# A change to a kernel

A Trainium2 kernel in raw Bass. Each change is traced through the code before it is run; then its result is given, and at the end why.

## The inputs

From the reference program:

~~~python
kernel_name = 'mk_flamingo_gated_d1_seqx_r4_1e13eb'
~~~

The reference program's inputs, by name, type and shape:

~~~text
x: float32 [2, 1024, 256]
ctx_1024: float32 [2, 77, 256]
g_xattn: float32 [1]
g_ffn: float32 [1]
L0_xattn_Wq: float32 [256, 512]
L0_xattn_Wk: float32 [256, 512]
L0_xattn_Wv: float32 [256, 512]
L0_xattn_Wo: float32 [512, 256]
L0_xattn_bo: float32 [256]
L0_ffn_w1: float32 [1024, 256]
L0_ffn_b1: float32 [1024]
L0_ffn_w2: float32 [256, 1024]
L0_ffn_b2: float32 [256]
~~~

## The kernel

This version passes the check below. Parts that the changes do not touch are left out, as marked.

~~~python
from contextlib import ExitStack
import concourse.bass as bass
from concourse import mybir
ALU = mybir.AluOpType
ACT = mybir.ActivationFunctionType
AX = mybir.AxisListType
F32 = mybir.dt.float32
BF16 = mybir.dt.bfloat16
F32R = mybir.dt.float32r
I8 = mybir.dt.int8
P = 128
B, N, D = 2, 1024, 256
M = 77
H, HD = 8, 64
INNER = H * HD
F = 1024
DK = D // P
PAIRS = H // 2
HALF = H // 2 * M
HM = H * M
MP = 2 * M
MW = 80
HMP = H * MW
MC = HMP // P
FC = F // P
TB = N // P
TILES = B * TB
TP = TILES // 2
SCALE = float(HD) ** -0.5
EPS = 1e-5
AQ, WQ = 16.0, 64.0
WARM = 6
FIRST_OF = tuple(range(0, TILES, 2))
BIAS_IN = {TILES - 5: (TILES - 9, TILES - 8), TILES - 4: (TILES - 7, TILES - 6), TILES - 3: (TILES - 5, TILES - 4),
           TILES - 2: (TILES - 3,), TILES - 1: (TILES - 2,)}
K_LAST = TILES - 4
HEAD0 = 1
WIN = 32
FLANK = WIN // 2
WINDOWS = HMP // 2 // WIN
EVEN = ((0, 0), (1, 0), (2, 0), (3, 1)), ((4, 1), (5, 2), (2, 1), (7, 2)), ((8, 3), (9, 3), (6, 2), (7, 3))
ODD = ((2, 0), (3, 1), (0, 0), (1, 0)), ((2, 1), (7, 2), (4, 1), (5, 2)), ((6, 2), (7, 3), (8, 3), (9, 3))
assert HEAD0 + M <= MW and HMP % P == 0 and 2 * MW == 5 * WIN and P == 4 * WIN
PARTS = ((0, 0), (0, 1), (1, 0))
def flamingo_kernel(nc, x, ctx_in, g_xattn, g_ffn, wq, wk, wv, wo, bo, w1, b1, w2, b2, out):
    x_v = x.rearrange("b (p t) d -> p b t d", p=P)
    out_v = out.rearrange("b (p t) d -> p b t d", p=P)
    with ExitStack() as stack:
        def sb(name, shape, dt=F32):
            return stack.enter_context(nc.sbuf_tensor(name, shape, dt))
        def ps(name, shape):
            return stack.enter_context(nc.psum_tensor(name, shape, F32))
        def sem(name):
            return stack.enter_context(nc.semaphore(name))
        x_sb = sb("x_sb", [P, TILES, D])
        ctx_sb = sb("ctx_sb", [M, B, D])
        wq_sb = sb("wq_sb", [P, DK, INNER])
        wk_sb = sb("wk_sb", [P, DK, INNER])
        wv_sb = sb("wv_sb", [P, DK, INNER])
        wo_sb = sb("wo_sb", [P, PAIRS, D])
# ... lines 61 to 80 left out
        w1T = sb("w1T", [P, DK, F], BF16)
        w2T = sb("w2T", [P, FC, D], BF16)
        b1q = sb("b1q", [P, FC], I8)
        b1z = sb("b1z", [P, FC])
        b2q = sb("b2q", [P, D], I8)
        b2_gated = sb("b2_gated", [P, D])
        tg = sb("tg", [P, 2])
        st1 = sb("st1", [P, TILES, 6])
        mv1 = sb("mv1", [P, TILES, 2])
        ve1 = sb("ve1", [P, TILES])
        rstd1 = sb("rstd1", [P, TILES])
        xn = sb("xn", [P, 2, D])
        xT = sb("xT", [P, 2, 2, DK, P], F32R)
        mx = sb("mx", [P, 2, H])
        probs = sb("probs", [P, 2, HMP])
        den = sb("den", [P, 2, H])
        rden = sb("rden", [P, 2, H])
        pT = sb("pT", [P, 2, 2, HMP], F32R)
        st2 = sb("st2", [P, 2, 6])
        mv2 = sb("mv2", [P, 2, 2])
        ve2 = sb("ve2", [P, 2, 1])
        rstd2 = sb("rstd2", [P, 2, 1])
        nm2 = sb("nm2", [P, 2, 1])
        yq = sb("yq", [P, 2, D], I8)
        x2T = sb("x2T", [P, TP, DK, 2, P], BF16)
        hid_q = sb("hid_q", [P, 4, 512], I8)
        hid = sb("hid", [P, TP, FC, 2, P], BF16)
        sc_ps = ps("sc_ps", [P, 2, 512])
        tr_ps = ps("tr_ps", [P, 1024])
        h_ps = ps("h_ps", [P, 2, 512])
        of_ps = ps("of_ps", [P, 2, 512])
        pT_ps = tr_ps[:, 0:HMP]
        xT_ps = tr_ps[:, HMP:HMP + D]
        attn_ps = of_ps[:, 0, 0:D]
        yT_ps = of_ps[:, 0, D:D + P // 2]
        ffn_ps = of_ps[:, 1, 0:D]
        wT_ps = of_ps[:, 1, :]
        tr_banks = tr_ps[:, :].rearrange("p (a m) -> p a m", a=2)
        sc_v = sc_ps[:, :, 0:HALF].rearrange("p a (h m) -> p a h m", m=M)
        yT_last = {T: sc_ps[:, T % 2, 0:P // 2] for T in range(TILES - 4, TILES)}
        ffn_last = {TILES - 5: of_ps[:, 0, 0:D], TILES - 4: tr_ps[:, 0:D], TILES - 3: tr_ps[:, 512:512 + D],
                    TILES - 2: sc_ps[:, 0, 0:D], TILES - 1: sc_ps[:, 1, 0:D]}
        def yT_of(T):
            return yT_last[T] if T in yT_last else yT_ps
        def ffn_of(T):
            return ffn_last[T] if T in ffn_last else ffn_ps
        def values_of(j):
            return vz[:, :, 2 * j:2 * j + 2, FLANK + HEAD0:FLANK + HEAD0 + M].rearrange("p b c m -> p c b m")
        def probs_v(T):
            return probs[:, T % 2, :].rearrange("p (h m) -> p h m", m=MW)[:, :, HEAD0:HEAD0 + M]
        k_banks = tr_banks, sc_ps
        q_banks = of_ps[:, 0, 0:D], of_ps[:, 1, 0:D], h_ps[:, 0, 0:D], h_ps[:, 1, 0:D]
        v_banks = of_ps[:, 1, 0:2 * MP], tr_ps[:, 0:2 * MP]
        def values_psum(j):
            return v_banks[j].rearrange("p (c b m) -> p c b m", c=2, b=B)
        a_banks = {(0, 0): of_ps, (1, 0): sc_ps, (0, 1): tr_banks, (1, 1): h_ps}
        def a_psum_of(c, half, b):
            return a_banks[c, half][:, :, 0:2 * MP].rearrange("p q (j b m) -> p q j b m", j=2, b=B)[:, :, :, b, :]
        def a_part(a, half):
            return a.rearrange("p (q j m) -> p q j m", q=2, m=M)[:, :, 2 * half:2 * half + 2, :]
        a_units = ((0, 0), (1, 0), (0, 1), (1, 1))
        def u_of(b, n, part):
            first, end = ((0, 2), (3, 5), (2, 3))[n]
            return u_sb[:, part, MC * b + first:MC * b + end, :].rearrange("p c n -> p (c n)")
        u_banks = {(0, 0): h_ps[:, 0, :], (0, 1): h_ps[:, 1, :], (0, 2): ffn_ps,
                   (1, 0): h_ps[:, 0, :], (1, 1): h_ps[:, 1, :], (1, 2): ffn_ps}
# ... lines 147 to 153 left out
            "zeroed", "ident_set", "consts", "vz_zero", "pad_set"))
        ctxT_psum, ctxT_ready = sem("ctxT_psum"), sem("ctxT_ready")
        k_psum, k01_ready, k23_ready = sem("k_psum"), sem("k01_ready"), sem("k23_ready")
        wqT_psum, wqT_even, wqT_odd = sem("wqT_psum"), sem("wqT_even"), sem("wqT_odd")
        a_psum, a_high, a_ready = sem("a_psum"), sem("a_high"), sem("a_ready")
        a1_copied, a1_high, a1_low = sem("a1_copied"), sem("a1_high"), sem("a1_low")
        u_copied, u_low_pool = sem("u_copied"), sem("u_low_pool")
        v_psum, v01_ready, v23_ready = sem("v_psum"), sem("v01_ready"), sem("v23_ready")
        u_psum, u_high, u_ready = sem("u_psum"), sem("u_high"), sem("u_ready")
        tg_ready, bo_high, bo_low, bo_rows = sem("tg_ready"), sem("bo_high"), sem("bo_low"), sem("bo_rows")
        w1_rounded, w2_rounded, wT_psum, w1T_ready, w2T_ready = (sem(n) for n in (
            "w1_rounded", "w2_rounded", "wT_psum", "w1T_ready", "w2T_ready"))
        b1_step, b1_ready, b2_step, b2_ready = sem("b1_step"), sem("b1_ready"), sem("b2_step"), sem("b2_ready")
        st1_done, mv1_ready, ve1_ready, rstd1_ready = (sem(n) for n in (
            "st1_done", "mv1_ready", "ve1_ready", "rstd1_ready"))
        xn_first, xn_ready, xT_psum, xT_high, xT_ready = sem("xn_first"), sem("xn_ready"), sem("xT_psum"), sem("xT_high"), sem("xT_ready")
        scores_ready, max_ready, centered, exp_done = sem("scores_ready"), sem("max_ready"), sem("centered"), sem("exp_done")
        den_ready, rden_ready, probs_ready = sem("den_ready"), sem("rden_ready"), sem("probs_ready")
        pT_psum, pT_high, pT_low = sem("pT_psum"), sem("pT_high"), sem("pT_low")
        attn_psum, x1_ready = sem("attn_psum"), sem("x1_ready")
        st2_done, mv2_ready, ve2_ready, rstd2_ready = (sem(n) for n in (
            "st2_done", "mv2_ready", "ve2_ready", "rstd2_ready"))
        ve2_dve = sem("ve2_dve")
        yq_ready, yT_psum, x2T_ready = sem("yq_ready"), sem("yT_psum"), sem("x2T_ready")
        hid_psum, hid_rounded, hid_ready = sem("hid_psum"), sem("hid_rounded"), sem("hid_ready")
        hid_rounded_dve, hid_ready_dve = sem("hid_rounded_dve"), sem("hid_ready_dve")
        bias_added = sem("bias_added")
        ffn_psum, result_ready, stored = sem("ffn_psum"), sem("result_ready"), sem("stored")
        block = stack.enter_context(nc.Block())
        def live(T):
            return 0 <= T < TILES
        @block.sync
        def _(sp):
            sp.dma_start(ctx_sb[:, 0, :], ctx_in[0, :, :]).then_inc(ctx_in_sb, 16)
            sp.dma_start(wk_sb[:, 0, :], wk[0:P, :]).then_inc(wk_in[0], 16)
            sp.dma_start(wq_sb[:, :, :], wq.rearrange("(c p) n -> p c n", p=P)).then_inc(wq_in, 16)
            sp.dma_start(x_sb[:, 0:2, :], x_v[:, 0, 0:2, :]).then_inc(x_in[0], 16)
            sp.dma_start(wv_sb[:, :, :], wv.rearrange("(c p) n -> p c n", p=P)).then_inc(wv_in, 16)
            sp.dma_start(x_sb[:, 2:4, :], x_v[:, 0, 2:4, :]).then_inc(x_in[1], 16)
            sp.dma_start(x_sb[:, 4:6, :], x_v[:, 0, 4:6, :]).then_inc(x_in[2], 16)
            sp.dma_start(wo_sb[:, :, :], wo.rearrange("(c p) n -> p c n", p=P)).then_inc(wo_in, 16)
            sp.dma_start(bo_sb[:, :], bo.rearrange("(a n) -> a n", a=1)).then_inc(bo_in, 16)
            sp.dma_start(g_sb[:, 0:1], g_xattn.rearrange("(a n) -> a n", a=1).to_broadcast([P, 1])).then_inc(g_in, 16)
            sp.dma_start(g_sb[:, 1:2], g_ffn.rearrange("(a n) -> a n", a=1).to_broadcast([P, 1])).then_inc(g_in, 16)
            sp.dma_start(w1_sb[:, :, :].rearrange("p (q e) d -> p q e d", e=2),
                         w1.rearrange("(q p e) d -> p q e d", p=P, e=2)).then_inc(w1_in, 16)
            sp.dma_start(x_sb[:, 6:8, :], x_v[:, 0, 6:8, :]).then_inc(x_in[3], 16)
            sp.dma_start(b1_sb[:, :].rearrange("p (q e) -> p q e", e=2),
                         b1.rearrange("(q p e) -> p q e", p=P, e=2)).then_inc(b1_in, 16)
            sp.dma_start(b2_sb[:, :], b2.rearrange("(a n) -> a n", a=1).to_broadcast([P, D])).then_inc(b2_in, 16)
            sp.dma_start(x_sb[:, 8:16, :], x_v[:, 1, :, :]).then_inc(x_in[4], 16)
            sp.dma_start(w2_sb[:, :, :], w2.rearrange("(c p) n -> p c n", p=P)).then_inc(w2_in, 16)
            for p in range(TP - 1):
                b, t = 2 * p // TB, 2 * p % TB
                sp.wait_ge(result_ready, 2 * p + 2)
                sp.dma_start(out_v[:, b, t:t + 2, :], x_sb[:, 2 * p:2 * p + 2, :]).then_inc(stored, 16)
            for T in range(TILES - 2, TILES):
                sp.wait_ge(result_ready, T + 1)
                sp.dma_start(out_v[:, T // TB, T % TB, :], x_sb[:, T, :]).then_inc(stored, 16)
            sp.wait_ge(stored, 16 * (TP + 1))
        @block.gpsimd
        def _(pool):
            nc.gpsimd.memset(ident[:, :], 0.0).then_inc(zeroed, 1)
            pool.wait_ge(zeroed, 1)
            nc.gpsimd.affine_select(out=ident[:, :], in_=ident[:, :], compare_op=ALU.not_equal, fill=1.0, base=0,
                                    pattern=[[-1, P]], channel_multiplier=1).then_inc(ident_set, 1)
            pool.wait_ge(ident_set, 1)
            nc.gpsimd.tensor_copy(ident_b[:, :], ident[:, :]).then_inc(consts, 1)
            nc.gpsimd.memset(mhalf[:, :], -0.5).then_inc(consts, 1)
            def rstd_first(first, end):
                t = slice(first, end)
                pool.wait_ge(mv1_ready, end)
                if first == 0:
                    pool.wait_ge(consts, 2)
                nc.gpsimd.tensor_scalar(ve1[:, t], mv1[:, t, 1], EPS, 1.0, ALU.add, ALU.mult).then_inc(ve1_ready, 1)
                pool.wait_ge(ve1_ready, len([T for T in FIRST_OF if T <= first]))
                nc.gpsimd.tensor_tensor(rstd1[:, t], ve1[:, t], mhalf[:, 0:end - first], ALU.pow).then_inc(rstd1_ready, end - first)
            def softmax_scale(T):
                pool.wait_ge(rden_ready, T + 1)
                nc.gpsimd.tensor_tensor(probs_v(T), probs_v(T), rden[:, T % 2, :].unsqueeze(2).to_broadcast([P, H, M]),
                                        ALU.mult).then_inc(probs_ready, 1)
            def normalise_second(T):
                i = T % 2
                if T == TILES - 1:
                    pool.wait_ge(ve2_dve, 2)
                else:
                    pool.wait_ge(mv2_ready, T + 1)
                    variance_second(T)
                nc.gpsimd.tensor_tensor(rstd2[:, i, :], ve2[:, i, :], mhalf[:, 0:1], ALU.pow).then_inc(rstd2_ready, 1)
                if T + 2 == TILES - 1:
                    softmax_scale(T + 2)
                pool.wait_ge(rstd2_ready, T + 1)
                if T >= 2:
                    pool.wait_ge(yT_psum, T - 1)
                nc.gpsimd.tensor_scalar(yq[:, i, :], x_sb[:, T, :], nm2[:, i, 0:1], rstd2[:, i, 0:1],
                                        ALU.add, ALU.mult).then_inc(yq_ready, 1)
            def variance_second(T):
                i = T % 2
                nc.gpsimd.tensor_scalar(ve2[:, i, :], mv2[:, i, 1:2], EPS, 1.0 / (AQ * AQ), ALU.add, ALU.mult).then_inc(ve2_ready, 1)
                nc.gpsimd.tensor_scalar(nm2[:, i, :], mv2[:, i, 0:1], -1.0, 1.0, ALU.mult, ALU.mult).then_inc(ve2_ready, 1)
                pool.wait_ge(ve2_ready, 2 * T + 2)
            def a1_parts(c):
                pool.wait_ge(a1_copied, 3 + c)
                nc.gpsimd.tensor_copy(a_sb[:, 0, 1, c, :], a1_whole[:, c, :]).then_inc(a1_high, 1)
                pool.wait_ge(a1_high, c + 1)
                nc.gpsimd.tensor_tensor(a_sb[:, 1, 1, c, :], a1_whole[:, c, :], a_sb[:, 0, 1, c, :].bitcast(F32),
                                        ALU.subtract).then_inc(a1_low, 1)
            def u_low(b, n):
                pool.wait_ge(u_high, 3 * b + n + 1)
                pool.wait_ge(u_copied, 1 if b == 0 else 2 + n)
                nc.gpsimd.tensor_tensor(u_of(b, n, 1), u_whole[:, n, :], u_of(b, n, 0).bitcast(F32),
                                        ALU.subtract).then_inc(u_low_pool, 1)
            def bias_parts():
                pool.wait_ge(bo_in, 16)
                nc.gpsimd.tensor_copy(bo_parts[:, 0, :], bo_sb[:, :]).then_inc(bo_high, 1)
                pool.wait_ge(bo_high, 1)
                nc.gpsimd.tensor_tensor(bo_parts[:, 1, :], bo_sb[:, :], bo_parts[:, 0, :].bitcast(F32),
                                        ALU.subtract).then_inc(bo_low, 1)
            def bias_rows(b):
                if b == 0:
                    pool.wait_ge(bo_low, 1)
                    pool.wait_ge(u_ready, 1)
                else:
                    pool.wait_ge(u_low_pool, 2)
                nc.gpsimd.tensor_copy(u_sb[0:1, :, MC * b, :], bo_parts[:, :, :].bitcast(F32)).then_inc(bo_rows, 1)
            def hidden_widen(k, n):
                p, half = k // 2, k % 2
                pool.wait_ge(hid_rounded, 2 * k + 1 + n if k <= K_LAST else K_LAST + k + 2)
                c = 4 * half + 2 * n
                nc.gpsimd.tensor_copy(hid[:, p, c:c + 2, :, :].rearrange("p c i r -> p (c i r)"),
                                      hid_q[:, (2 * k + n) % 4, :]).then_inc(hid_ready, 1)
            def hidden_bias():
                pool.wait_ge(b1_in, 16)
                nc.gpsimd.tensor_scalar(b1q[:, :], b1_sb[:, :], WQ, 1.0, ALU.mult, ALU.mult).then_inc(b1_step, 1)
                pool.wait_ge(b1_step, 1)
                nc.gpsimd.tensor_scalar(b1z[:, :], b1q[:, :], AQ / WQ, 1.0, ALU.mult, ALU.mult).then_inc(b1_ready, 1)
            def output_bias():
                pool.wait_ge(b2_in, 16)
                nc.gpsimd.tensor_scalar(b2q[:, :], b2_sb[:, :], WQ, 1.0, ALU.mult, ALU.mult).then_inc(b2_step, 1)
                pool.wait_ge(b2_step, 1)
                pool.wait_ge(tg_ready, 1)
                nc.gpsimd.tensor_scalar(b2_gated[:, :], b2q[:, :], 1.0 / WQ, tg[:, 1:2], ALU.mult, ALU.mult).then_inc(b2_ready, 1)
            def add_bias(T):
                if T == 0:
                    pool.wait_ge(b2_ready, 1)
                pool.wait_ge(yq_ready, T + 1)
                nc.gpsimd.tensor_tensor(x_sb[:, T, :], x_sb[:, T, :], b2_gated[:, :], ALU.add).then_inc(bias_added, 1)
            rstd_first(0, 2)
            a1_parts(0)
            rstd_first(2, 4)
            bias_parts()
            softmax_scale(0)
            bias_rows(0)
            u_low(0, 1)
            hidden_bias()
            for s in range(TILES):
                if live(s - 1):
                    normalise_second(s - 1)
                if live(s + 2):
                    softmax_scale(s + 1)
                if s == 0:
                    a1_parts(1)
                if s % 2 == 1 and s < TILES - 4:
                    rstd_first(s + 3, s + 5)
                if s == 1:
                    output_bias()
                if s in (2, 3):
                    u_low(1, s - 2)
                if s == 6:
                    bias_rows(1)
                if s >= 4:
                    hidden_widen(s - 4, 0)
                    hidden_widen(s - 4, 1)
                for T in BIAS_IN.get(s, (s - 4,) if live(s - 4) else ()):
                    add_bias(T)
            normalise_second(TILES - 1)
            hidden_widen(K_LAST + 1, 0)
            add_bias(TILES - 1)
            hidden_widen(K_LAST + 2, 0)
            hidden_widen(K_LAST + 3, 0)
        @block.scalar
        def _(act):
            def xT_copy(T):
                act.wait_ge(xT_psum, T + 1)
                nc.scalar.copy(xT[:, T % 2, 0, :, :].rearrange("p c n -> p (c n)"), xT_ps).then_inc(xT_high, 1)
            def minus_centred(T):
                act.wait_ge(mv1_ready, T + 1)
                act.wait_ge(xT_psum, T - 1)
                nc.scalar.activation(xn[:, T % 2, :], x_sb[:, T, :], ACT.Identity, bias=mv1[:, T, 0:1],
                                     scale=-1.0).then_inc(xn_ready, 1)
            def exponentials(T):
                act.wait_ge(rstd1_ready, T + 1)
                act.wait_ge(centered, T + 1)
                nc.scalar.activation(probs_v(T), probs_v(T), ACT.Exp, scale=rstd1[:, T:T + 1]).then_inc(exp_done, 1)
            def a_copy(n):
                c, half = a_units[n]
                act.wait_ge(a_psum, n + 1)
                nc.scalar.copy(a_part(a_sb[:, 0, 0, c, :], half), a_psum_of(c, half, 0)).then_inc(a_high, 1)
            def a1_copy(n):
                c, half = a_units[n]
                act.wait_ge(a_psum, n + 1)
                if half == 1:
                    act.wait_ge(a_ready, n + 1)
                nc.scalar.copy(a_part(a1_whole[:, c, :], half), a_psum_of(c, half, 1)).then_inc(a1_copied, 1)
            def u_copy_whole(b, n):
                act.wait_ge(u_psum, 3 * b + n + 1)
                if (b, n) == (1, 1):
                    act.wait_ge(u_low_pool, 1)
                nc.scalar.copy(u_whole[:, n, :], u_banks[b, n]).then_inc(u_copied, 1)
            def u_copy(b, n):
                act.wait_ge(u_psum, 3 * b + n + 1)
                nc.scalar.copy(u_of(b, n, 0), u_banks[b, n]).then_inc(u_high, 1)
            def pT_copy(T):
                act.wait_ge(pT_psum, T + 1)
                nc.scalar.copy(pT[:, T % 2, 0, :], pT_ps).then_inc(pT_high, 1)
            def hidden_round(k, n):
                p, half = k // 2, k % 2
                act.wait_ge(hid_psum, 2 * k + n + 1)
                if k == K_LAST + 2:
                    act.wait_ge(hid_ready_dve, 1)
                elif k == K_LAST + 3:
                    act.wait_ge(hid_ready, 2 * K_LAST + 1)
                elif k >= 2:
                    act.wait_ge(hid_ready, 2 * k + n - 3)
                for c in range(2):
                    chunk = 4 * half + 2 * n + c
                    ins = nc.scalar.activation(hid_q[:, (2 * k + n) % 4, D * c:D * c + D], h_ps[:, n, D * c:D * c + D],
                                               ACT.Relu, bias=b1z[:, chunk:chunk + 1])
                ins.then_inc(hid_rounded, 1)
            def rowsT_second(T):
                act.wait_ge(yT_psum, T + 1)
                nc.scalar.copy(x2T[:, T // 2, :, T % 2, :],
                               yT_of(T).bitcast(I8).rearrange("p (r c) -> p c r", c=DK)).then_inc(x2T_ready, 1)
            def round_weights(w_in, w_sb, w_q, done):
                act.wait_ge(w_in, 16)
                src, dst = w_sb[:, :, :].rearrange("p a b -> p (a b)"), w_q[:, :, :].rearrange("p a b -> p (a b)")
                for h in range(2):
                    nc.scalar.activation(dst[:, 1024 * h:1024 * h + 1024], src[:, 1024 * h:1024 * h + 1024], ACT.Copy,
                                         scale=WQ).then_inc(done, 1)
            def w1T_copy():
                act.wait_ge(wT_psum, 1)
                src = wT_ps.bitcast(I8).rearrange("p (n c) -> p c n", c=DK)
                for c in range(DK):
                    nc.scalar.activation(w1T[:, c, :], src[:, c, :], ACT.Copy, scale=1 / WQ).then_inc(w1T_ready, 1)
            def w2T_copy():
                act.wait_ge(wT_psum, 2)
                src = wT_ps.bitcast(I8).rearrange("p (q n e) -> p e q n", q=4, e=2)
                dst = w2T[:, :, :].rearrange("p (q e) n -> p e q n", e=2)
                for e in range(2):
                    nc.scalar.activation(dst[:, e, :, :], src[:, e, :, :], ACT.Copy, scale=1 / (WQ * AQ)).then_inc(w2T_ready, 1)
            act.dma_start(ctx_sb[:, 1, :], ctx_in[1, :, :]).then_inc(ctx_in_sb, 16)
            act.dma_start(wk_sb[:, 1, :], wk[P:2 * P, :]).then_inc(wk_in[1], 16)
# ... lines 406 to 422 left out
            a1_copy(3)
            act.wait_ge(vz_zero, 1)
            act.wait_ge(v_psum, 1)
            nc.scalar.copy(values_of(0), values_psum(0)).then_inc(v01_ready, 1)
            minus_centred(2)
            minus_centred(3)
            act.wait_ge(v_psum, 2)
            nc.scalar.copy(values_of(1), values_psum(1)).then_inc(v23_ready, 1)
            xT_copy(2)
            exponentials(0)
            u_copy(0, 0)
            u_copy(0, 1)
            u_copy_whole(0, 1)
            u_copy(0, 2)
            minus_centred(4)
            act.wait_ge(g_in, 32)
            nc.scalar.activation(tg[:, :], g_sb[:, :], ACT.Tanh).then_inc(tg_ready, 1)
            for s in range(TILES):
                if live(s + 1):
                    exponentials(s + 1)
                pT_copy(s)
                if live(s + 3):
                    xT_copy(s + 3)
                if s in (3, 4):
                    rowsT_second(s - 2)
                if live(s + 4) and s > 0:
                    minus_centred(s + 4)
                if s in (2, 5):
                    rowsT_second(s - 2)
                if s == 0:
                    round_weights(w1_in, w1_sb, w1q, w1_rounded)
                if s == 1:
                    w1T_copy()
                if s == 4:
                    act.wait_ge(b1_ready, 1)
                if s >= 4:
                    hidden_round(s - 4, 0)
                if s >= 6:
                    rowsT_second(s - 2)
                if s >= 4:
                    hidden_round(s - 4, 1)
                if s == 2:
                    for n in range(2):
                        u_copy(1, n)
                        u_copy_whole(1, n)
                if s == 3:
                    u_copy(1, 2)
# ... lines 470 to 478 left out
            hidden_round(K_LAST + 3, 0)
        @block.vector
        def _(dve):
            nc.vector.memset(vz[:, :, :, :], 0.0).then_inc(vz_zero, 1)
            for i in range(2):
                pads = probs[:, i, :].rearrange("p (h m) -> p h m", m=MW)
                nc.vector.memset(pads[:, :, HEAD0 + M:MW], 0.0).then_inc(pad_set, 1)
                nc.vector.memset(pads[:, 1:H, 0:HEAD0], 0.0).then_inc(pad_set, 1)
                nc.vector.memset(pads[:, 0, 0:HEAD0], 1.0).then_inc(pad_set, 1)
            def stats_first(first, end):
                dve.wait_ge(x_in[min(first, TB) // 2], 16)
                for T in range(first, end):
                    nc.vector.bn_stats(st1[:, T, :], x_sb[:, T, :]).then_inc(st1_done, 1)
                for T in range(first, end):
                    dve.wait_ge(st1_done, T + 1)
                    nc.vector.bn_aggr(mv1[:, T, :], st1[:, T, :]).then_inc(mv1_ready, 1)
            def center(T):
                i = T % 2
                dve.wait_ge(scores_ready, T + 1)
                nc.vector.tensor_reduce(mx[:, i, :].rearrange("p (a h) -> p a h", a=2), sc_v, AX.X,
                                        ALU.max).then_inc(max_ready, 1)
                dve.wait_ge(max_ready, T + 1)
                if T >= 2:
                    dve.wait_ge(pT_psum, T - 1)
                nc.vector.tensor_tensor(probs_v(T).rearrange("p (a h) m -> p a h m", a=2), sc_v,
                                        mx[:, i, :].rearrange("p (a h) -> p a h", a=2).unsqueeze(3)
                                        .to_broadcast([P, 2, H // 2, M]), ALU.subtract).then_inc(centered, 1)
            def denominators(T):
                i = T % 2
                dve.wait_ge(exp_done, T + 1)
                nc.vector.tensor_reduce(den[:, i, :], probs_v(T), AX.X,
                                        ALU.add).then_inc(den_ready, 1)
                dve.wait_ge(den_ready, T + 1)
                nc.vector.reciprocal(rden[:, i, :], den[:, i, :]).then_inc(rden_ready, 1)
            def a_low(n):
                c, half = a_units[n]
                dve.wait_ge(a_high, n + 1)
                if half == 0:
                    dve.wait_ge(a1_copied, n + 1)
                nc.vector.tensor_tensor(a_part(a_sb[:, 1, 0, c, :], half), a_psum_of(c, half, 0),
                                        a_part(a_sb[:, 0, 0, c, :], half).bitcast(F32), ALU.subtract).then_inc(a_ready, 1)
            def u_low(b, n):
                dve.wait_ge(u_high, 3 * b + n + 1)
                nc.vector.tensor_tensor(u_of(b, n, 1), u_banks[b, n], u_of(b, n, 0).bitcast(F32), ALU.subtract).then_inc(u_ready, 1)
            def rowsT_low(T):
                i = T % 2
                dve.wait_ge(xT_high, T + 1)
                nc.vector.tensor_tensor(xT[:, i, 1, :, :].rearrange("p c n -> p (c n)"), xT_ps,
                                        xT[:, i, 0, :, :].rearrange("p c n -> p (c n)").bitcast(F32),
                                        ALU.subtract).then_inc(xT_ready, 1)
            def probsT_low(T):
                dve.wait_ge(pT_high, T + 1)
                if live(T + 3):
                    dve.wait_ge(xT_high, T + 4)
                nc.vector.tensor_tensor(pT[:, T % 2, 1, :], pT_ps, pT[:, T % 2, 0, :].bitcast(F32),
                                        ALU.subtract).then_inc(pT_low, 1)
            def residual(T):
                dve.wait_ge(attn_psum, T + 1)
                nc.vector.scalar_tensor_tensor(out=x_sb[:, T, :], in0=attn_ps, scalar=tg[:, 0:1], in1=x_sb[:, T, :],
                                               op0=ALU.mult, op1=ALU.add).then_inc(x1_ready, 1)
            def stats_second(T):
                dve.wait_ge(x1_ready, T + 1)
                nc.vector.bn_stats(st2[:, T % 2, :], x_sb[:, T, :]).then_inc(st2_done, 1)
                dve.wait_ge(st2_done, T + 1)
                nc.vector.bn_aggr(mv2[:, T % 2, :], st2[:, T % 2, :]).then_inc(mv2_ready, 1)
            def result(T):
                dve.wait_ge(bias_added, T + 1)
                dve.wait_ge(ffn_psum, T + 1)
                nc.vector.scalar_tensor_tensor(out=x_sb[:, T, :], in0=ffn_of(T), scalar=tg[:, 1:2], in1=x_sb[:, T, :],
                                               op0=ALU.mult, op1=ALU.add).then_inc(result_ready, 1)
            def hidden_round(k):
                dve.wait_ge(hid_psum, 2 * k + 2)
                if k == K_LAST + 1:
                    dve.wait_ge(hid_ready, 2 * K_LAST)
                else:
                    dve.wait_ge(hid_ready_dve, k - K_LAST)
                for c in range(2):
                    chunk = 4 * (k % 2) + 2 + c
                    ins = nc.vector.tensor_scalar(hid_q[:, (2 * k + 1) % 4, D * c:D * c + D], h_ps[:, 1, D * c:D * c + D],
                                                  b1z[:, chunk:chunk + 1], 0.0, ALU.add, ALU.max)
                ins.then_inc(hid_rounded_dve, 1)
            def hidden_widen(k, n):
                if k == K_LAST:
                    dve.wait_ge(hid_rounded, 2 * k + n + 1)
                else:
                    dve.wait_ge(hid_rounded_dve, k - K_LAST)
                c = 4 * (k % 2) + 2 * n
                nc.vector.tensor_copy(hid[:, k // 2, c:c + 2, :, :].rearrange("p c i r -> p (c i r)"),
                                      hid_q[:, (2 * k + n) % 4, :]).then_inc(hid_ready_dve, 1)
            for j in range(1, PAIRS, 2):
                dve.wait_ge(wqT_psum, j + 1)
                nc.vector.tensor_scalar(wqT[:, j, :], q_banks[j], -SCALE, 1.0, ALU.mult, ALU.mult).then_inc(wqT_odd, 1)
            dve.wait_ge(k_psum, 2)
            nc.vector.tensor_copy(kT[:, 2:4, :], k_banks[1][:, :, 0:MP]).then_inc(k23_ready, 1)
            stats_first(0, 2)
            for T in range(2):
                dve.wait_ge(mv1_ready, T + 1)
                nc.vector.tensor_scalar(xn[:, T, :], x_sb[:, T, :], mv1[:, T, 0:1], -1.0, ALU.subtract,
                                        ALU.mult).then_inc(xn_first, 1)
            for n in range(len(a_units)):
                a_low(n)
            dve.wait_ge(xT_high, 2)
            nc.vector.tensor_tensor(xT[:, :, 1, :, :].rearrange("p i c n -> p i (c n)"),
                                    of_ps[:, 0, :].rearrange("p (i n) -> p i n", i=2),
                                    xT[:, :, 0, :, :].rearrange("p i c n -> p i (c n)").bitcast(F32),
                                    ALU.subtract).then_inc(xT_ready, 2)
            stats_first(2, 4)
            center(0)
            rowsT_low(2)
            stats_first(4, 5)
            denominators(0)
            u_low(0, 0)
            center(1)
            u_low(0, 2)
            stats_first(5, 6)
            dve.wait_ge(tg_ready, 1)
            for s in range(TILES):
                if live(s - 1):
                    residual(s - 1)
                    stats_second(s - 1)
                if live(s + 1):
                    denominators(s + 1)
                probsT_low(s)
                if live(s + 3):
                    rowsT_low(s + 3)
                if s == 4:
                    u_low(1, 2)
                if live(s - 6):
                    result(s - 6)
                if 1 <= s and live(s + 5):
                    stats_first(s + 5, s + 6)
                if live(s + 2):
                    center(s + 2)
            residual(TILES - 1)
            stats_second(TILES - 1)
            last = (TILES - 1) % 2
            dve.wait_ge(mv2_ready, TILES)
            nc.vector.tensor_scalar(ve2[:, last, :], mv2[:, last, 1:2], EPS, 1.0 / (AQ * AQ), ALU.add, ALU.mult).then_inc(ve2_dve, 1)
            nc.vector.tensor_scalar(nm2[:, last, :], mv2[:, last, 0:1], -1.0, 1.0, ALU.mult, ALU.mult).then_inc(ve2_dve, 1)
            hidden_widen(K_LAST, 0)
            result(TILES - 6)
            hidden_widen(K_LAST, 1)
            hidden_round(K_LAST + 1)
            hidden_widen(K_LAST + 1, 1)
            result(TILES - 5)
            hidden_round(K_LAST + 2)
            hidden_widen(K_LAST + 2, 1)
            result(TILES - 4)
            hidden_round(K_LAST + 3)
            hidden_widen(K_LAST + 3, 1)
            for T in range(TILES - 3, TILES):
                result(T)
        @block.tensor
        def _(pe):
            def warm_up(cols):
                nc.tensor.matmul(of_ps[:, 1, 0:cols], nc.const_aps.tensor(1.0, [P, P], BF16),
                                 nc.const_aps.tensor(1.0, [P, cols], BF16), start=True, stop=True)
            def keysT(w, done, pairs, bank):
                for j in pairs:
                    at = MP * (j % 2)
                    for c in range(DK):
                        ins = nc.tensor.matmul(bank[:, at:at + MP], w[:, c, P * j:P * j + P], ctxT[:, c, :],
                                               start=(c == 0), stop=(c == DK - 1))
                ins.then_inc(done, 1)
            def keys(c, pairs):
                for j in pairs:
                    ins = nc.tensor.matmul(k_banks[j // 2][:, j % 2, 0:MP], wk_sb[:, c, P * j:P * j + P], ctxT[:, c, :],
                                           start=(c == 0), stop=(c == DK - 1))
                if c == DK - 1:
                    ins.then_inc(k_psum, 1)
            def score_weights(c, half):
                for j in range(2 * half, 2 * half + 2):
                    for q in range(2):
                        rows, at = slice(HD * q, HD * q + HD), MP * (j % 2)
                        ins = nc.tensor.matmul(a_banks[c, half][:, q, at:at + MP], wqT[rows, j, P * c:P * c + P],
                                               kT[rows, j, :], start=True, stop=True, tile_position=(HD * q, 0))
                ins.then_inc(a_psum, 1)
            def output_window(b, q, w, j):
                rows, at = slice(HD * q, HD * q + HD), FLANK + WIN * w - MW * j
                chunk, row = (WINDOWS * q + w) // 4, WIN * ((WINDOWS * q + w) % 4)
                bank, col = ((0, 0), (0, D), (2, 0), (1, 0), (1, D))[chunk]
                two = w % 5 == 2
                return nc.tensor.matmul(u_banks[b, bank][row:row + WIN, col:col + D], vz[rows, b, j, at:at + WIN],
                                        wo_sb[rows, j, :], start=not two or j % 2 == 0, stop=not two or j % 2 == 1,
                                        tile_position=(HD * q, row))
            def output_weights(b):
                for r in range(3):
                    if (b, r) == (0, 1):
                        pe.wait_ge(v23_ready, 1)
                    for i in range(4):
                        even = output_window(b, 0, *EVEN[r][i])
                        odd = output_window(b, 1, *ODD[r][i])
                even.then_inc(u_psum, 1)
                odd.then_inc(u_psum, 2)
            def probsT_read(T):
                pe.wait_ge(pT_low, T + 1)
            def rowsT(T):
                pe.wait_ge(xn_ready, T - 1)
                pe.wait_ge(xT_ready, T)
                if T >= 4:
                    probsT_read(T - 4)
                for c in range(DK):
                    ins = nc.tensor.transpose(xT_ps[:, P * c:P * c + P], xn[:, T % 2, P * c:P * c + P], ident[:, :])
                ins.then_inc(xT_psum, 1)
            def scores(T):
# ... lines 684 to 689 left out
                for p, q in PARTS:
                    if q == 1 and T == 0:
                        pe.wait_ge(a_ready, len(a_units))
                    if p == 1:
                        pe.wait_ge(xT_ready, T + 1)
# ... lines 695 to 700 left out
            def probsT(T):
                pe.wait_ge(probs_ready, T + 1)
                if T > 0:
                    probsT_read(T - 1)
                else:
                    pe.wait_ge(pad_set, 6)
                pe.wait_ge(xT_ready, min(T + 3, TILES))
                for c in range(MC):
                    ins = nc.tensor.transpose(pT_ps[:, P * c:P * c + P], probs[:, T % 2, P * c:P * c + P], ident[:, :])
                ins.then_inc(pT_psum, 1)
            def attend(T):
                pe.wait_ge(pT_high, T + 1)
                if T > 0:
                    pe.wait_ge(x1_ready, T)
                if 1 < T < TILES - 2:
                    pe.wait_ge(x2T_ready, T - 1)
# ... lines 717 to 723 left out
                for p, q in PARTS:
                    if p == 1:
                        pe.wait_ge(pT_low, T + 1)
                    if T == 0 and q == 1:
                        pe.wait_ge(u_ready, 2)
                        pe.wait_ge(u_low_pool, 1)
                    for c in range(MC):
                        first, last = (c, p, q) == (0, *PARTS[0]), (c, p, q) == (MC - 1, *PARTS[-1])
                        ins = nc.tensor.matmul(attn_ps, pT[:, T % 2, p, P * c:P * c + P], u_sb[:, q, MC * (T // TB) + c, :],
                                               start=first, stop=last)
                ins.then_inc(attn_psum, 1)
            def quantisedT(T):
                pe.wait_ge(yq_ready, T + 1)
                if T not in yT_last:
                    pe.wait_ge(x1_ready, T + 2)
                else:
                    pe.wait_ge(centered, TILES)
                    if T - 2 in yT_last:
                        pe.wait_ge(x2T_ready, T - 1)
                ins = nc.tensor.transpose(yT_of(T).bitcast(BF16), yq[:, T % 2, :].bitcast(BF16), ident_b[:, :])
                ins.then_inc(yT_psum, 1)
            def hidden(k):
# ... lines 746 to 751 left out
                for n in range(2):
                    if k > K_LAST + 1:
                        pe.wait_ge(*((hid_rounded, K_LAST + k + 1) if n == 0 else (hid_rounded_dve, k - K_LAST - 1)))
                    elif k > 0:
                        pe.wait_ge(hid_rounded, 2 * k + n - 1)
                    for c in range(2):
# ... lines 758 to 763 left out
            def ffn_half(T, half):
                p, i = T // 2, T % 2
                k = 2 * p + half
                if k < K_LAST:
                    pe.wait_ge(hid_ready, 2 * k + 2)
                else:
                    pe.wait_ge(hid_ready_dve, k - K_LAST + 2)
                if k > K_LAST:
# ... lines 772 to 776 left out
            def ffn_out(T):
                if T == 0:
                    pe.wait_ge(w2T_ready, 2)
                elif T not in ffn_last:
                    pe.wait_ge(result_ready, T)
                ffn_half(T, 0)
                ffn_half(T, 1)
            def weights1T():
                pe.wait_ge(w1_rounded, 2)
                pe.wait_ge(u_ready, 2)
                pe.wait_ge(consts, 1)
                for n in range(FC):
                    ins = nc.tensor.transpose(wT_ps.bitcast(BF16)[:, P * n:P * n + P], w1q[:, n, :].bitcast(BF16), ident_b[:, :])
                ins.then_inc(wT_psum, 1)
            def weights2T():
                pe.wait_ge(w2_rounded, 2)
                pe.wait_ge(u_ready, 3)
                for q in range(4):
                    for o in range(DK):
                        n = DK * q + o
                        ins = nc.tensor.transpose(wT_ps.bitcast(BF16)[:, P * n:P * n + P],
                                                  w2q[:, o, D * q:D * q + D].bitcast(BF16), ident_b[:, :])
                ins.then_inc(wT_psum, 1)
# ... lines 800 to 837 left out
            keysT(wv_sb, v_psum, (0, 1), v_banks[0])
            pe.wait_ge(a_high, len(a_units))
            pe.wait_ge(a_ready, 2)
            pe.wait_ge(a1_copied, 2)
# ... lines 842 to 850 left out
            for s in range(TILES):
                if live(s + 3):
                    rowsT(s + 3)
                probsT(s)
# ... lines 855 to 865 left out
                if s >= 6:
                    ffn_out(s - 6)
                if live(s + 2):
                    scores(s + 2)
                attend(s)
            hidden(K_LAST)
            quantisedT(TILES - 2)
            ffn_out(TILES - 6)
            pe.wait_ge(x1_ready, TILES)
            ffn_half(TILES - 5, 0)
            hidden(K_LAST + 1)
# ... lines 877 to 886 left out
_INS = ['x', 'ctx_1024', 'g_xattn', 'g_ffn', 'L0_xattn_Wq', 'L0_xattn_Wk', 'L0_xattn_Wv', 'L0_xattn_Wo', 'L0_xattn_bo',
        'L0_ffn_w1', 'L0_ffn_b1', 'L0_ffn_w2', 'L0_ffn_b2']
_OUTS = [((2, 1024, 256), 'float32')]
def kernel(**inputs):
# ... lines 891 to 896 left out
    for name in _INS:
        a = _np.ascontiguousarray(inputs[name])
        arrays[f"in_{name}_dram"] = a
        args.append(nc.dram_tensor(f"in_{name}_dram", a.shape, _mybir.dt.from_np(a.dtype), kind="ExternalInput").ap())
    for i, (shape, dtype) in enumerate(_OUTS):
        dt = _mybir.dt.from_np(_np.dtype(dtype))
        args.append(nc.dram_tensor(f"out_{i}_dram", shape, dt, kind="ExternalOutput").ap())
    flamingo_kernel(nc, *args)
    r = _run(nc, [arrays], core_ids=[0])
    got = tuple(r.results[0][f"out_{i}_dram"] for i in range(len(_OUTS)))
    return got[0]
~~~

## The check

Each version is built for the chip and then run in the instruction-level simulator with its race detector on. The run must end, and the outputs must be finite and agree with the reference within bounds. A version can fail by a data race, a semaphore race, a deadlock, NaN or inf, wrong values, a read of memory that it has not written, or a refusal by the build. The simulator fills memory that was never written with NaN and refuses most reads of bytes that still belong to an earlier tile.

## Change 1, to the kernel above

~~~diff
--- before.py
+++ after.py
@@ -34,6 +34,7 @@
 BIAS_IN = {TILES - 5: (TILES - 9, TILES - 8), TILES - 4: (TILES - 7, TILES - 6), TILES - 3: (TILES - 5, TILES - 4),
            TILES - 2: (TILES - 3,), TILES - 1: (TILES - 2,)}
 K_LAST = TILES - 4
+ACT_STATS = range(3, TILES - 1)
 HEAD0 = 1
 WIN = 32
 FLANK = WIN // 2
@@ -101,6 +102,9 @@
         ve2 = sb("ve2", [P, 2, 1])
         rstd2 = sb("rstd2", [P, 2, 1])
         nm2 = sb("nm2", [P, 2, 1])
+        sum2 = sb("sum2", [P, TILES])
+        sq2 = sb("sq2", [P, TILES])
+        squares = sb("squares", [P, D])
         yq = sb("yq", [P, 2, D], I8)
         x2T = sb("x2T", [P, TP, DK, 2, P], BF16)
         hid_q = sb("hid_q", [P, 4, 512], I8)
@@ -174,6 +178,7 @@
         st2_done, mv2_ready, ve2_ready, rstd2_ready = (sem(n) for n in (
             "st2_done", "mv2_ready", "ve2_ready", "rstd2_ready"))
         ve2_dve = sem("ve2_dve")
+        nm2_ready, sq2_ready = sem("nm2_ready"), sem("sq2_ready")
         yq_ready, yT_psum, x2T_ready = sem("yq_ready"), sem("yT_psum"), sem("x2T_ready")
         hid_psum, hid_rounded, hid_ready = sem("hid_psum"), sem("hid_rounded"), sem("hid_ready")
         hid_rounded_dve, hid_ready_dve = sem("hid_rounded_dve"), sem("hid_ready_dve")
@@ -232,26 +237,33 @@
                 pool.wait_ge(rden_ready, T + 1)
                 nc.gpsimd.tensor_tensor(probs_v(T), probs_v(T), rden[:, T % 2, :].unsqueeze(2).to_broadcast([P, H, M]),
                                         ALU.mult).then_inc(probs_ready, 1)
+            def stats_on_act(T):
+                return len([t for t in ACT_STATS if t <= T])
+            def minus_mean_second(T):
+                pool.wait_ge(x1_ready, T + 1)
+                nc.gpsimd.tensor_scalar(nm2[:, T % 2, :], sum2[:, T:T + 1], -1.0 / D, 1.0, ALU.mult, ALU.mult).then_inc(nm2_ready, 1)
             def normalise_second(T):
                 i = T % 2
                 if T == TILES - 1:
                     pool.wait_ge(ve2_dve, 2)
+                elif T in ACT_STATS:
+                    pool.wait_ge(sq2_ready, stats_on_act(T))
+                    nc.gpsimd.tensor_scalar(ve2[:, i, :], sq2[:, T:T + 1], 1.0 / (D * AQ * AQ), EPS / (AQ * AQ), ALU.mult,
+                                            ALU.add).then_inc(ve2_ready, 1)
                 else:
                     pool.wait_ge(mv2_ready, T + 1)
-                    variance_second(T)
+                    nc.gpsimd.tensor_scalar(ve2[:, i, :], mv2[:, i, 1:2], EPS, 1.0 / (AQ * AQ), ALU.add, ALU.mult).then_inc(ve2_ready, 1)
+                    nc.gpsimd.tensor_scalar(nm2[:, i, :], mv2[:, i, 0:1], -1.0, 1.0, ALU.mult, ALU.mult).then_inc(nm2_ready, 1)
+                if T < TILES - 1:
+                    pool.wait_ge(ve2_ready, T + 1)
                 nc.gpsimd.tensor_tensor(rstd2[:, i, :], ve2[:, i, :], mhalf[:, 0:1], ALU.pow).then_inc(rstd2_ready, 1)
-                if T + 2 == TILES - 1:
-                    softmax_scale(T + 2)
                 pool.wait_ge(rstd2_ready, T + 1)
+                if T < TILES - 1:
+                    pool.wait_ge(nm2_ready, T + 1)
                 if T >= 2:
                     pool.wait_ge(yT_psum, T - 1)
                 nc.gpsimd.tensor_scalar(yq[:, i, :], x_sb[:, T, :], nm2[:, i, 0:1], rstd2[:, i, 0:1],
                                         ALU.add, ALU.mult).then_inc(yq_ready, 1)
-            def variance_second(T):
-                i = T % 2
-                nc.gpsimd.tensor_scalar(ve2[:, i, :], mv2[:, i, 1:2], EPS, 1.0 / (AQ * AQ), ALU.add, ALU.mult).then_inc(ve2_ready, 1)
-                nc.gpsimd.tensor_scalar(nm2[:, i, :], mv2[:, i, 0:1], -1.0, 1.0, ALU.mult, ALU.mult).then_inc(ve2_ready, 1)
-                pool.wait_ge(ve2_ready, 2 * T + 2)
             def a1_parts(c):
                 pool.wait_ge(a1_copied, 3 + c)
                 nc.gpsimd.tensor_copy(a_sb[:, 0, 1, c, :], a1_whole[:, c, :]).then_inc(a1_high, 1)
@@ -307,10 +319,16 @@
             u_low(0, 1)
             hidden_bias()
             for s in range(TILES):
-                if live(s - 1):
+                if live(s - 1) and s - 1 in ACT_STATS:
+                    minus_mean_second(s - 1)
+                    if live(s + 1):
+                        softmax_scale(s + 1)
                     normalise_second(s - 1)
-                if live(s + 2):
-                    softmax_scale(s + 1)
+                else:
+                    if live(s - 1):
+                        normalise_second(s - 1)
+                    if live(s + 1):
+                        softmax_scale(s + 1)
                 if s == 0:
                     a1_parts(1)
                 if s % 2 == 1 and s < TILES - 4:
@@ -341,6 +359,10 @@
                 act.wait_ge(xT_psum, T - 1)
                 nc.scalar.activation(xn[:, T % 2, :], x_sb[:, T, :], ACT.Identity, bias=mv1[:, T, 0:1],
                                      scale=-1.0).then_inc(xn_ready, 1)
+            def squares_second(T):
+                act.wait_ge(nm2_ready, T + 1)
+                nc.scalar.activation(squares[:, :], x_sb[:, T, :], ACT.Square, bias=nm2[:, T % 2, 0:1],
+                                     accum_out=sq2[:, T:T + 1]).then_inc(sq2_ready, 1)
             def exponentials(T):
                 act.wait_ge(rstd1_ready, T + 1)
                 act.wait_ge(centered, T + 1)
@@ -443,6 +465,8 @@
                 pT_copy(s)
                 if live(s + 3):
                     xT_copy(s + 3)
+                if s - 1 in ACT_STATS:
+                    squares_second(s - 1)
                 if s in (3, 4):
                     rowsT_second(s - 2)
                 if live(s + 4) and s > 0:
@@ -536,10 +560,14 @@
                 dve.wait_ge(attn_psum, T + 1)
                 nc.vector.scalar_tensor_tensor(out=x_sb[:, T, :], in0=attn_ps, scalar=tg[:, 0:1], in1=x_sb[:, T, :],
                                                op0=ALU.mult, op1=ALU.add).then_inc(x1_ready, 1)
+            def residual_summed(T):
+                dve.wait_ge(attn_psum, T + 1)
+                nc.vector.scalar_tensor_tensor(out=x_sb[:, T, :], in0=attn_ps, scalar=tg[:, 0:1], in1=x_sb[:, T, :],
+                                               op0=ALU.mult, op1=ALU.add, accum_out=sum2[:, T:T + 1]).then_inc(x1_ready, 1)
             def stats_second(T):
                 dve.wait_ge(x1_ready, T + 1)
                 nc.vector.bn_stats(st2[:, T % 2, :], x_sb[:, T, :]).then_inc(st2_done, 1)
-                dve.wait_ge(st2_done, T + 1)
+                dve.wait_ge(st2_done, T + 1 - len([t for t in ACT_STATS if t <= T]))
                 nc.vector.bn_aggr(mv2[:, T % 2, :], st2[:, T % 2, :]).then_inc(mv2_ready, 1)
             def result(T):
                 dve.wait_ge(bias_added, T + 1)
@@ -593,7 +621,9 @@
             stats_first(5, 6)
             dve.wait_ge(tg_ready, 1)
             for s in range(TILES):
-                if live(s - 1):
+                if live(s - 1) and s - 1 in ACT_STATS:
+                    residual_summed(s - 1)
+                elif live(s - 1):
                     residual(s - 1)
                     stats_second(s - 1)
                 if live(s + 1):
@@ -612,7 +642,7 @@
             residual(TILES - 1)
             stats_second(TILES - 1)
             last = (TILES - 1) % 2
-            dve.wait_ge(mv2_ready, TILES)
+            dve.wait_ge(mv2_ready, TILES - len(ACT_STATS))
             nc.vector.tensor_scalar(ve2[:, last, :], mv2[:, last, 1:2], EPS, 1.0 / (AQ * AQ), ALU.add, ALU.mult).then_inc(ve2_dve, 1)
             nc.vector.tensor_scalar(nm2[:, last, :], mv2[:, last, 0:1], -1.0, 1.0, ALU.mult, ALU.mult).then_inc(ve2_dve, 1)
             hidden_widen(K_LAST, 0)
~~~

### Trace

1. The diff, in order:
   - `ACT_STATS = range(3, TILES - 1)` is T = 3..14, 12 tiles.
   - New SBUF: `sum2`, `sq2` ([P,16] each) and `squares` ([P,256]). New semaphores: `nm2_ready`, `sq2_ready`.
   - Pool: `minus_mean_second` is added. `normalise_second` gets three branches, `variance_second` is folded in, and `ve2_ready` now counts 1 per tile. `softmax_scale(15)` leaves `normalise_second(13)`.
   - Pool loop: for ACT_STATS tiles the order is minus-mean, softmax scale, normalise.
   - ACT: `squares_second(s-1)` goes after `xT_copy(s+3)`.
   - DVE: `residual_summed` with `accum_out=sum2`, `st2_done` and `mv2_ready` targets lowered, and no `stats_second` for 3..14.

2. DVE counts. `stats_second` runs for T = 0, 1, 2, 15. The targets on `st2_done` are 1, 2, 3 and 16-12 = 4, and each is met by that call's own `bn_stats`. `mv2_ready` reaches 4 after T=15, and the tail waits for TILES-12 = 4. Pool waits on `mv2_ready` only for T = 0..2, targets 1..3. These agree.

3. Pool counts.
   - `ve2_ready` gets one increment for each T = 0..14, target T+1. T=15 skips it and uses `ve2_dve` 2.
   - `nm2_ready` gets 1, 2, 3 from T = 0..2 inside `normalise_second`. At s=4 `minus_mean_second(3)` makes it 4, which is what `squares_second(3)` waits for. At s=15 it reaches 15.
   - `sq2_ready`: `stats_on_act(3)` = 1, middle T=8 gives 6, T=14 gives 12. ACT runs squares at s = 4..15, 12 increments.
   - Each of the three has one incrementing engine and rising targets.

4. Is every softmax scale still issued once? `softmax_scale(0)` comes before the loop. s=0 takes the else branch and issues 1, s=1..3 issue 2..4, s=4..14 issue 5..15. At s=15 `live(16)` is false. `probs_ready` gets 16 increments in tile order.

5. Can the new ACT-Pool round trip lock? Take s=8.
   - Pool issues minus-mean(7), needing `x1_ready` 8. DVE makes it with residual(7) at s=8, after attend(7) of PE step 7.
   - Pool scale(9) needs `rden_ready` 10: DVE denominators(9), from ACT exponentials(9), first in ACT's step 8.
   - Pool normalise(7) needs squares(7). Before it ACT has exponentials(9), pT_copy(8) and xT_copy(11). pT_copy(8) needs `probs_ready` 9, scaled in Pool step 7. xT_copy(11) needs PE rowsT(11), whose printed waits are minus_centred(11) from ACT step 7, `xT_ready` 11 and `pT_low` 8 from DVE step 7.
   - squares(7) needs `nm2_ready` 8, which Pool issued before any wait on ACT's squares.
   - Pool's earlier hidden_widen(3) needs ACT hidden_round(3), in ACT step 7.
   - The first trip s=4 has the same shape, with `sq2_ready` target 1. At s=15 Pool needs squares(14), and ACT needs minus-mean(14), which needs residual(14) and attend(14). No printed cycle appears. Bodies of `hidden`, `scores` and `attend` are partly left out, as is part of the PE loop, but none of those printed is edited.

6. Is x_sb[T] read by ACT while written? The DVE write raises `x1_ready`, Pool waits for it, then increments `nm2_ready`, on which ACT waits. The next writer is `add_bias(T)` on Pool, behind `yq_ready` T+1, itself behind `sq2_ready`. For pairs in BIAS_IN, s=13 adds 11 and 12 after normalise(12), and s=14 adds 13 after normalise(13). The read is fenced on both sides.

7. nm2 slot reuse. Minus-mean(T) overwrites the slot of T-2. ACT's squares(T-2) finished, since Pool passed its `sq2_ready` wait in normalise(T-2). yq(T-2) is behind: yq(T-1) at Pool waited `yT_psum` T-2, hence PE, hence `yq_ready` T-2, and the slot's last reader is yq(T-2) itself on Pool. Minus-mean(T)'s own wait for `x1_ready` T+1 orders the overwrite after the read: residual(T) follows attend(T), which PE issues after quantisedT(T-2), and quantisedT(T-2) waits for `yq_ready` T-1.

8. DVE writes `nm2` and `ve2` slot 1 for T=15; slot 1's last readers are pow(13), yq(13) and squares(13). Formerly `softmax_scale(15)` was issued after pow(13); now it precedes. Does anything still order pow(13)? yq(13) waits `rstd2_ready` 14 and `sq2_ready`, so ordering yq(13) covers all three. yq(13) was already after the scale in the old text, so that scale never ordered its nm2 read. The order must run through `quantisedT(13)` waiting on `yq_ready` 14 ahead of attend(15) on PE. Its call site is left out; `quantisedT(TILES - 2)` follows the loop, so 13 belongs inside it, and the diff leaves PE untouched.

9. `squares` is one buffer written 12 times, without readers. squares(T) waits `nm2_ready` T+1, issued after normalise(T-1) waited for squares(T-1): write follows completed write. `sum2` and `sq2` use a fresh column per tile, written before `x1_ready` and `sq2_ready` respectively. No column outside 3..14 is read.

10. Removed waits. DVE loses its own `x1_ready` wait for 3..14. DVE's next touch of x_sb[T] is `result(T)`, behind `bias_added`. PE still uses `x1_ready` for of_ps bank 0: attend(T) waits T, quantisedT(T) waits T+2, and attend waits `x2T_ready`, separating ACT's yT read from DVE's residual read in that bank.

11. Arithmetic. nm2 = -sum/256. Square(x + nm2) summed is 256·var; times 1/(256·256) plus EPS/256 equals (var+EPS)/AQ², the old value. The sum accumulates op1=add results. Centring first avoids cancellation.

12. Legality. The residual has one PSUM tensor and one SBUF tensor, with an fp32 accumulator in SBUF. The Trainium skill lists Square, a [128,1] bias pointer and an accumulator output adding along the free dim on its ScalarE pages. For DVE it says ops may write out their accumulator; it does not say which reduce `scalar_tensor_tensor` uses, a remaining doubt. Pool operands are all SBUF. Growth is 1152 bytes per partition; the full total cannot be formed, with declarations left out. Two more semaphores are few.

13. Weighing: no count, cycle or unordered pair was found. The riskiest new access is ACT's read of x_sb[T] and nm2 between DVE's residual and Pool's bias add, closed by `pool.wait_ge(sq2_ready, stats_on_act(T))`. The residual risks are the DVE accumulator form and the left-out PE call of quantisedT(13). The forecast is a pass.

Verdict before the run: it passes the check (chance of passing: 82 in 100).

### Result

The version passed the check. It also gave the right result on a Trainium2 chip.

## Why change 1 passed

A near version deadlocked:

~~~text
DeadlockException: Deadlock detected!
simulate(): machine quiescent with 11 timeline(s) still parked — deadlock:
  Core 0: DVE is stuck at I-1218 (BNStatsAggregate, kernel.py:571): st2_done (Sem178) is 4 and must be >= 16. Everything found on this core that adds to it has run; DVE I-1216 (BNStats, kernel.py:569) is the last in program order.
  Core 0: SP is stuck at I-80 (DMACopy, kernel.py:214): result_ready (Sem195) is 10 and must be >= 12. DVE I-1226 (TensorScalarPtr, kernel.py:575) would add 1, but comes 5 instructions after I-1218, where DVE is stuck; 5 more instructions would add to it.
[cut]
~~~

From that version to this one:

~~~diff
--- before.py
+++ after.py
@@ -568,5 +568,5 @@
                 dve.wait_ge(x1_ready, T + 1)
                 nc.vector.bn_stats(st2[:, T % 2, :], x_sb[:, T, :]).then_inc(st2_done, 1)
-                dve.wait_ge(st2_done, T + 1)
+                dve.wait_ge(st2_done, T + 1 - len([t for t in ACT_STATS if t <= T]))
                 nc.vector.bn_aggr(mv2[:, T % 2, :], st2[:, T % 2, :]).then_inc(mv2_ready, 1)
             def result(T):
~~~

The easiest place to break is the count on `st2_done`. The loop now sends tiles in `ACT_STATS` (3 to 14, twelve tiles) to `residual_summed`, so `stats_second` runs only for tiles 0, 1, 2 and 15. `bn_stats` therefore adds to `st2_done` only four times.

The line `dve.wait_ge(st2_done, T + 1 - len([t for t in ACT_STATS if t <= T]))` gives targets 1, 2, 3 and 16 - 12 = 4. Each is met by the `bn_stats` just before it. The tail wait on `mv2_ready`, `TILES - len(ACT_STATS)`, is also 4.

The near version kept `dve.wait_ge(st2_done, T + 1)`. Tiles 0 to 2 still match there, but tile 15 asks for 16. The message says exactly this: DVE is stuck at I-1218, `st2_done` is 4 and must be >= 16, and the `BNStats` I-1216 is the last instruction that adds to it. SP is only a victim: its `result_ready` is 10 and must be >= 12, and the next `result` lies behind DVE's stuck instruction.

The rule, from the code and the message, is that a wait target must not exceed the increments that can come before it. The new ACT read of `x_sb` and `nm2` is also fenced: `nm2_ready` precedes it, and `pool.wait_ge(sq2_ready, stats_on_act(T))` holds back the Pool writes that follow.

The trace in hindsight. Step 2 decided it: it recounted `st2_done` and `mv2_ready` as 4 at the end, the number in the near version's message. Step 5 then followed the new Pool and ACT round trip and found no printed cycle. Step 6 closed the new read.

Step 7 is off by one: the wait for `yT_psum` T-2 in normalise(T-1) covers the transposes up to tile T-3, so it shows yq(T-3) done, not yq(T-2). Its conclusion rests on what it says next, the wait for `x1_ready` T+1 in minus-mean(T), which lies behind quantisedT(T-2) on PE and so behind yq(T-2). Steps 5 and 8 rested partly on left-out PE lines; step 8 inferred the place of `quantisedT(13)`.

The result settles step 12's doubts: the build accepted `accum_out` on `scalar_tensor_tensor` and the added space, and the values agreed, in the simulator and in the chip run. It also shows that the left-out lines hold no deadlock on this program.

To carry over. When some tiles of a loop are moved off a path that increments a semaphore, recount every wait on that semaphore, and on those derived from it, for the tiles that remain, above all the first one after the gap.
